# A change to a kernel

A Trainium2 kernel in Tile for eight cores. Each change is traced through the code before it is run; then its result is given, and at the end why.

## The inputs

From the reference program:

~~~python
kernel_name = 'mk_conv_preact_d4_conv_nhwc256_4b056c'
~~~

The reference program's inputs, by name, type and shape, before any split over the cores:

~~~text
x: bfloat16 [16, 64, 64, 256]
L0_conv_embeddings: bfloat16 [256, 1024]
L1_conv_Wf: bfloat16 [256, 32]
L1_conv_bf: bfloat16 [32]
L1_conv_Wg: bfloat16 [256, 32]
L1_conv_bg: bfloat16 [32]
L1_conv_Wh: bfloat16 [256, 256]
L1_conv_bh: bfloat16 [256]
L2_conv_w1: bfloat16 [256]
L2_conv_b1: bfloat16 [1]
L2_conv_w2: bfloat16 [256]
L2_conv_b2: bfloat16 [1]
L2_conv_w3: bfloat16 [256]
L2_conv_b3: bfloat16 [1]
L3_conv_w_qkv: bfloat16 [256, 384]
L3_conv_w_out: bfloat16 [128, 256]
L3_conv_b_out: bfloat16 [256]
L3_conv_gamma: bfloat16 [256]
L3_conv_beta: bfloat16 [256]
~~~

## The kernel

This version passes the check below.

~~~python
from concourse import bass, mybir
from concourse.libnrt import get_dma_mask_from_physical, logical_to_physical_core_id, PhysicalAddress, TRN2_NUM_CORES_PER_NODE
from concourse.masks import make_identity, make_block_diagonal
F32 = mybir.dt.float32
BF = mybir.dt.bfloat16
U32 = mybir.dt.uint32
ALU = mybir.AluOpType
ACT = mybir.ActivationFunctionType
AX = mybir.AxisListType
NSM = 2
NG = 8
NT = 4
NK = NG * NT
T = 512
C = 256
KC = 1024
GROUPS = [list(range(8))]
def input_shard_spec():
    return {"x": (("core_a", "core_b", "hbm"), None, None, None)}
def kernel(tc, ins, outs):
    nc = tc.nc
    V, S, G, PE = nc.vector, nc.scalar, nc.gpsimd, nc.tensor
    out = outs[0]
    with (
        tc.sbuf_pool(name="const", bufs=1) as cp,
        tc.sbuf_pool(name="work", bufs=2) as wp,
        tc.psum_pool(name="pss", bufs=2) as pss,
        tc.psum_pool(name="psm", bufs=3) as psm,
        tc.psum_pool(name="psf", bufs=1) as psf,
        tc.tile_pool(name="dram", bufs=1, space=bass.MemoryType.DRAM) as dp,
    ):
        def mm(shape, dt=F32):
            return psm.tile(shape, dt, name="mm", tag="mm")
        xs = []
        for s in range(NSM):
            xs.append([cp.tile([128, NT, C], BF, name=f"x{s}_{g}") for g in range(NG)])
        for s in range(NSM):
            xin = ins["x"][s].rearrange("a b c -> (a b) c").rearrange("(g t p) c -> g p t c", p=128, t=NT)
            for g in range(NG):
                nc.sync.dma_start(out=xs[s][g][:], in_=xin[g])
        ident = cp.tile([128, 128], BF, name="ident")
        make_identity(nc, ident[:])
        identf = cp.tile([128, 128], F32, name="identf")
        make_identity(nc, identf[:])
        onesf = cp.tile([128, 128], F32, name="onesf")
        V.memset(onesf[:], 1.0)
        onesb = cp.tile([128, 128], BF, name="onesb")
        V.memset(onesb[:], 1.0)
        halff = cp.tile([128, 128], F32, name="halff")
        V.memset(halff[:], -0.5)
        mhalf = cp.tile([128, 16], F32, name="mhalf")
        V.memset(mhalf[:], -0.5)
        bd8 = cp.tile([128, 128], F32, name="bd8")
        make_block_diagonal(nc, bd8[:], 8)
        bgrp = cp.tile([128, 128], F32, name="bgrp")
        V.tensor_scalar(bgrp[:], bd8[:], 1.0 / (8 * 4096), None, ALU.mult)
        bd32 = cp.tile([128, 128], F32, name="bd32")
        make_block_diagonal(nc, bd32[:], 32)
        bd32s = bd32[:].rearrange("p (h e) -> p h e", h=4)
        emb = cp.tile([128, 2, KC], BF, name="emb")
        nc.scalar.dma_start(out=emb[:], in_=ins["L0_conv_embeddings"].rearrange("(k p) n -> p k n", p=128))
        wfg = cp.tile([128, 2, 64], BF, name="wfg")
        wh0 = wp.tile([128, 2, C], BF, name="sc", bufs=2)
        w3 = cp.tile([128, 2, 3], BF, name="w3")
        wqkv = cp.tile([128, 2, 384], BF, name="wqkv")
        wout = cp.tile([128, C], BF, name="wout")
        bfg = cp.tile([64, 1], BF, name="bfg")
        bhb = cp.tile([128, C], BF, name="bhb")
        b3 = cp.tile([128, 3], BF, name="b3")
        gam = cp.tile([128, C], BF, name="gam")
        bet = cp.tile([128, C], BF, name="bet")
        brow0 = cp.tile([1, C], BF, name="brow0")
        with nc.allow_non_contiguous_dma(reason="small weight vectors"):
            q = nc.scalar
            q.dma_start(out=wfg[:, :, 0:32], in_=ins["L1_conv_Wf"].rearrange("(k p) n -> p k n", p=128))
            q.dma_start(out=wfg[:, :, 32:64], in_=ins["L1_conv_Wg"].rearrange("(k p) n -> p k n", p=128))
            q.dma_start(out=wh0[:], in_=ins["L1_conv_Wh"].rearrange("(k p) n -> p k n", p=128))
            q.dma_start(out=wqkv[:], in_=ins["L3_conv_w_qkv"].rearrange("(k p) n -> p k n", p=128))
            q.dma_start(out=wout[:], in_=ins["L3_conv_w_out"][:, :])
            for i in range(3):
                q.dma_start(out=w3[:, :, i:i + 1], in_=ins[f"L2_conv_w{i + 1}"].rearrange("(k p o) -> p k o", p=128, o=1))
                q.dma_start(out=b3[:, i:i + 1], in_=ins[f"L2_conv_b{i + 1}"].rearrange("(o n) -> o n", o=1).to_broadcast([128, 1]))
            q.dma_start(out=bfg[0:32, :], in_=ins["L1_conv_bf"].rearrange("(n o) -> n o", o=1))
            q.dma_start(out=bfg[32:64, :], in_=ins["L1_conv_bg"].rearrange("(n o) -> n o", o=1))
            for t, n in ((bhb, "L1_conv_bh"), (gam, "L3_conv_gamma"), (bet, "L3_conv_beta")):
                q.dma_start(out=t[:], in_=ins[n].rearrange("(o n) -> o n", o=1).to_broadcast([128, C]))
            q.dma_start(out=brow0[:], in_=ins["L3_conv_b_out"].rearrange("(o n) -> o n", o=1))
        nse = cp.tile([128, KC], F32, name="nse")
        for h in range(2):
            esq = wp.tile([128, 2, 512], F32, name="sc", bufs=2)
            V.tensor_tensor(esq[:], emb[:, :, h * 512:(h + 1) * 512], emb[:, :, h * 512:(h + 1) * 512], ALU.mult)
            ps = mm([128, 512])
            for ch in range(2):
                PE.matmul(ps[:], halff[:], esq[:, ch, :], start=ch == 0, stop=ch == 1)
            V.tensor_copy(nse[:, h * 512:(h + 1) * 512], ps[:])
        tab = dp.tile([KC, C], BF, name="tab")
        tabs = wp.tile([128, 8, C], BF, name="sc", bufs=2)
        for kb in range(8):
            ps = mm([128, C], BF)
            for ch in range(2):
                PE.transpose(ps[:, ch * 128:(ch + 1) * 128], emb[:, ch, kb * 128:(kb + 1) * 128], ident[:])
            S.copy(tabs[:, kb, :], ps[:])
        nc.sync.dma_start(out=tab[:, :].rearrange("(k p) c -> p k c", p=128), in_=tabs[:])
        wh = cp.tile([128, 2, C], BF, name="wh")
        V.tensor_scalar(wh[:], wh0[:], 0.5, None, ALU.mult)
        bh = cp.tile([128, 2, C], F32, name="bh")
        for i in range(2):
            V.tensor_scalar(bh[:, i, :], bhb[:], 0.5, None, ALU.mult)
        b3f = cp.tile([128, 3], F32, name="b3f")
        V.tensor_copy(b3f[:], b3[:])
        bfgf = cp.tile([64, 1], F32, name="bfgf")
        V.tensor_copy(bfgf[:], bfg[:])
        wcat = cp.tile([128, 2 * C], BF, name="wcat")
        wtmp = wp.tile([128, C], F32, name="sc", bufs=2)
        wmean = cp.tile([128, 1], F32, name="wmean")
        V.tensor_reduce(wmean[:], wout[:], AX.X, ALU.add)
        V.tensor_scalar(wmean[:], wmean[:], -1.0 / C, None, ALU.mult)
        V.tensor_scalar(wtmp[:], wout[:], wmean[:], None, ALU.add)
        V.tensor_copy(wcat[:, 0:C], wtmp[:])
        V.tensor_tensor(wcat[:, C:], wtmp[:], gam[:], ALU.mult)
        brow = cp.tile([1, 2 * C], BF, name="brow")
        btmp = cp.tile([1, C], F32, name="btmp")
        bmean = cp.tile([1, 1], F32, name="bmean")
        V.tensor_reduce(bmean[:], brow0[:], AX.X, ALU.add)
        V.tensor_scalar(bmean[:], bmean[:], -1.0 / C, None, ALU.mult)
        V.tensor_scalar(btmp[:], brow0[:], bmean[:], 0.25, ALU.add, ALU.mult)
        V.tensor_copy(brow[:, 0:C], btmp[:])
        V.tensor_tensor(brow[:, C:], btmp[:], gam[0:1, :], ALU.mult)
        attn = []
        zcol = []
        for i in range(2):
            a = cp.tile([128, NT, 128], BF, name=f"attn{i}")
            G.memset(a[:], 0.0)
            attn.append(a)
            a = cp.tile([128, NK, 128], BF, name=f"zcol{i}")
            V.memset(a[:], 0.0)
            zcol.append(a)
        vext = []
        for i in range(2):
            a = cp.tile([128, NT, 130], BF, name=f"vext{i}")
            V.memset(a[:, :, 128:130], 1.0)
            vext.append(a)
        def copy(eng, o, i):
            if eng == "v":
                V.tensor_copy(o, i)
            else:
                S.copy(o, i)
        def new_sg():
            return wp.tile([128, NG, 4], F32, name="sg", bufs=3)
        def square(xt, eng):
            sq = wp.tile([128, NT, C], BF, name="sq", bufs=2)
            if eng == "s":
                S.activation(sq[:], xt[:], ACT.Square)
            else:
                (V if eng == "v" else G).tensor_tensor(sq[:], xt[:], xt[:], ALU.mult)
            return sq
        def sums(sg, g, xt, sq, ceng="v"):
            st = mm([128, 2, 2])
            for k, src in enumerate((xt, sq)):
                for ch in range(2):
                    for t in range(NT):
                        PE.matmul(st[:, ch, k:k + 1], src[:, t, ch * 128:(ch + 1) * 128], onesb[:, 0:1],
                                  start=t == 0, stop=t == NT - 1)
            copy(ceng, sg[:, g, :], st[:].rearrange("p b c -> p (b c)"))
        def stat(sg, g, xt, eng, lag, ceng="v"):
            sq = square(xt, eng)
            for _ in range(lag):
                yield
            sums(sg, g, xt, sq, ceng)
            yield
        def stat_fin(d, key, sg):
            gp = mm([128, 4])
            for r in range(NG):
                PE.matmul(gp[:], bgrp[:], sg[:, r, :], start=r == 0, stop=r == NG - 1)
            mv = wp.tile([128, 2, 2], F32, name="mv", bufs=4)
            V.tensor_copy(mv[:].rearrange("p a b -> p (a b)"), gp[:])
            rs = wp.tile([128, 2], F32, name="rs", bufs=4)
            nm = wp.tile([128, 2], F32, name="nm", bufs=4)
            V.tensor_tensor(rs[:], mv[:, :, 0], mv[:, :, 0], ALU.mult)
            V.tensor_tensor(rs[:], mv[:, :, 1], rs[:], ALU.subtract)
            V.tensor_scalar(rs[:], rs[:], 0.0, 1e-5, ALU.max, ALU.add)
            G.tensor_tensor(rs[:], rs[:], mhalf[:, 0:2], ALU.pow)
            yield
            V.scalar_tensor_tensor(nm[:], mv[:, :, 0], -1.0, rs[:], ALU.mult, ALU.mult)
            d[key] = (rs, nm)
            yield
        def normT(xt, rn, eng, hold=None):
            rs, nm = rn
            ps = mm([128, 2, T], BF)
            for ch in range(2):
                for t in range(NT):
                    PE.transpose(ps[:, ch, t * 128:(t + 1) * 128], xt[:, t, ch * 128:(ch + 1) * 128], ident[:])
            if hold:
                u = wp.tile([128, 2, T], BF, name="uh", bufs=20)
            else:
                u = wp.tile([128, 2, T], BF, name="uT", bufs=2)
            for ch in range(2):
                if eng[ch] == "v":
                    V.tensor_scalar(u[:, ch, :], ps[:, ch, :], rs[:, ch:ch + 1], nm[:, ch:ch + 1], ALU.mult, ALU.add)
                else:
                    S.activation(u[:, ch, :], ps[:, ch, :], ACT.Identity, bias=nm[:, ch:ch + 1], scale=rs[:, ch:ch + 1])
            return u
        def l0_chunk(d, xt, g, wide, sq_eng, u_eng):
            if g == 0:
                d["u0"] = normT(xt[0], d["rn0"], u_eng)
                yield
            u = d["u0"]
            for t in range(NT):
                sc = wp.tile([128, KC], F32, name="sc", bufs=2)
                m = wp.tile([128, 2], F32, name="m", bufs=4)
                big = pss.tile([128, 2, T], F32, name="sp", tag="sp") if wide else None
                for h in range(2):
                    ps = big[:, h, :] if wide else mm([128, 512])[:]
                    for ch in range(2):
                        PE.matmul(ps, u[:, ch, t * 128:(t + 1) * 128], emb[:, ch, h * 512:(h + 1) * 512],
                                  start=ch == 0, stop=ch == 1)
                    if not wide:
                        V.tensor_tensor_reduce(sc[:, h * 512:(h + 1) * 512], ps, nse[:, h * 512:(h + 1) * 512], 1.0,
                                               -3.0e38 if h == 0 else m[:, 0:1], ALU.add, ALU.max, accum_out=m[:, h:h + 1])
                    if h == 0:
                        if t == 2 and g < NG - 1:
                            d["u0"] = normT(xt[g + 1], d["rn0"], u_eng)
                        if t == 1 and g > 0:
                            sums(d["s1"], g - 1, xt[g - 1], d["sq1"], "s" if wide else "v")
                    yield
                if wide:
                    V.tensor_tensor_reduce(sc[:], big[:].rearrange("p a b -> p (a b)"), nse[:], 1.0, -3.0e38,
                                           ALU.add, ALU.max, accum_out=m[:, 1:2])
                ix = wp.tile([128, 8], U32, name="ix", bufs=4)
                V.max_index(ix[:], m[:, 1:2].to_broadcast([128, 8]), sc[:])
                G.indirect_dma_start(out=xt[g][:, t, :], out_offset=None, in_=tab[:, :],
                                     in_offset=bass.IndirectOffsetOnAxis(ap=ix[:, 0:1], axis=0), compute_op=ALU.add)
                if t == 0 and g > 0:
                    d["sq1"] = square(xt[g - 1], sq_eng)
                yield
            if g == NG - 1:
                sq = square(xt[g], "s" if wide else sq_eng)
                yield
                yield
                sums(d["s1"], g, xt[g], sq)
                yield
        def l1_chunk(d, xt, g, wide, u_eng, sq_eng):
            u = normT(xt[g], d["rn1"], u_eng)
            yield
            fg = wp.tile([32, 2, T], BF, name="fg", bufs=2)
            ps = mm([64, T])
            for ch in range(2):
                PE.matmul(ps[:], wfg[:, ch, :], u[:, ch, :], start=ch == 0, stop=ch == 1)
            for k in range(2):
                S.activation(fg[:, k, :], ps[32 * k:32 * k + 32, :], ACT.Identity, bias=bfgf[32 * k:32 * k + 32, :])
            if not wide:
                yield
            h = wp.tile([128, NT, C], BF, name="h", bufs=3)
            big = pss.tile([128, NT, C], F32, name="sp", tag="sp") if wide else None
            for tp in range(2):
                ps = big[:, 2 * tp:2 * tp + 2, :] if wide else mm([128, 2, C])[:]
                for t in range(2):
                    for ch in range(2):
                        PE.matmul(ps[:, t, :], u[:, ch, (2 * tp + t) * 128:(2 * tp + t + 1) * 128], wh[:, ch, :],
                                  start=ch == 0, stop=ch == 1)
                if not wide:
                    V.tensor_tensor(h[:, 2 * tp:2 * tp + 2, :], ps, bh[:], ALU.add)
                    yield
            if wide:
                V.tensor_tensor(h[:], big[:], bh[:, 0:1, :].to_broadcast([128, NT, C]), ALU.add)
                yield
            sp = mm([128, NT, 64])
            for t in range(NT):
                for r in range(2):
                    o = t * 128 + r * 64
                    PE.matmul(sp[r * 64:(r + 1) * 64, t, :], fg[:, 1, o:o + 64], fg[:, 0, o:o + 64], start=True, stop=True)
            at = attn[g % 2]
            for r in range(2):
                sl = slice(r * 64, (r + 1) * 64)
                th = wp.tile([128, NT, 64], F32, name="th", bufs=2) if r == 0 else th
                S.activation(th[sl], sp[sl, :, :], ACT.Tanh, scale=0.5)
                G.tensor_scalar(at[sl, :, sl], th[sl], 1.0, None, ALU.add)
            yield
            big = pss.tile([128, NT, C], F32, name="sp", tag="sp") if wide else None
            for tp in range(2):
                ps = big[:, 2 * tp:2 * tp + 2, :] if wide else mm([128, 2, C])[:]
                for k in range(2):
                    t = 2 * tp + k
                    PE.matmul(ps[:, k, :], at[:, t, :], h[:, t, :], start=True, stop=True)
                if not wide:
                    V.tensor_tensor(xt[g][:, 2 * tp:2 * tp + 2, :], ps, xt[g][:, 2 * tp:2 * tp + 2, :], ALU.add)
                    yield
            if wide:
                V.tensor_tensor(xt[g][:], big[:], xt[g][:], ALU.add)
                yield
            yield from stat(d["s2"], g, xt[g], sq_eng, 1 if wide else 4)
        def pr_chunk(d, xt, g, u_eng):
            u = normT(xt[g], d["rn2"], u_eng, hold="u2")
            d["u2"].append(u)
            yield
            pp = mm([128, NT, 4])
            for t in range(NT):
                for ch in range(2):
                    PE.matmul(pp[:, t, 0:3], u[:, ch, t * 128:(t + 1) * 128], w3[:, ch, :], start=ch == 0, stop=ch == 1)
            V.tensor_tensor(d["av"][:, g * NT:(g + 1) * NT, :], pp[:, :, 0:3],
                            b3f[:].unsqueeze(1).to_broadcast([128, NT, 3]), ALU.add)
            yield
        def l2_prep(d, s):
            av = d["av"]
            gm = wp.tile([128, 2], F32, name="gm")
            V.tensor_reduce(gm[:, 0:1], av[:, :, 0], AX.X, ALU.max)
            V.tensor_reduce(gm[:, 1:2], av[:, :, 0], AX.X, ALU.min)
            V.tensor_scalar(gm[:, 1:2], gm[:, 1:2], -1.0, None, ALU.mult)
            ncl = zcol[0]
            V.memset(ncl[:, :, 6:9], 1.0)
            ra = wp.tile([128, NK, 1], F32, name="ra")
            a0 = av[:, :, 0:1]
            V.tensor_copy(ncl[:, :, 0:3], a0.to_broadcast([128, NK, 3]))
            V.tensor_tensor(ra[:], a0, ncl[:, :, 0:1], ALU.subtract)
            V.tensor_copy(ncl[:, :, 3:5], ra[:].to_broadcast([128, NK, 2]))
            V.tensor_tensor(ncl[:, :, 5:6], ra[:], ncl[:, :, 3:4], ALU.subtract)
            yield
            pt = mm([2, 128])
            PE.transpose(pt[:], gm[:], identf[:])
            g4 = wp.tile([2, 1], F32, name="g4")
            V.tensor_reduce(g4[:], pt[:], AX.X, ALU.max)
            d4 = wp.tile([2, 2], F32, name="d4")
            V.tensor_scalar(d4[:], identf[0:2, 0:2], g4[:], None, ALU.mult)
            nr = wp.tile([128, NK, 128], BF, name="nr")
            d["nr"] = nr
            for h in range(4):
                pn = mm([128, 8, 128], BF)
                for j in range(8):
                    PE.transpose(pn[:, j, :], ncl[:, 8 * h + j, :], ident[:])
                copy("sv"[h % 2], nr[:, 8 * h:8 * h + 8, :], pn[:])
                yield
            pb = mm([128, 2])
            PE.matmul(pb[:], onesf[0:2, :], d4[:], start=True, stop=True)
            ex = wp.tile([128, 2], F32, name="ex")
            V.tensor_copy(ex[:], pb[:])
            tcq = wp.tile([128, NK, 2], F32, name="tcq")
            V.tensor_copy(tcq[:, :, 0], av[:, :, 1])
            pm = wp.tile([128, NK], F32, name="pm")
            V.tensor_scalar(pm[:], av[:, :, 1], ex[:, 0:1], -1.0, ALU.mult, ALU.mult)
            V.scalar_tensor_tensor(tcq[:, :, 1], av[:, :, 1], ex[:, 1:2], pm[:], ALU.mult, ALU.min)
            mcl = zcol[1]
            mc6 = mcl[:, :, 0:12].rearrange("p n (k j) -> p n k j", j=6)
            rt = wp.tile([128, NK, 2], F32, name="rt")
            V.tensor_copy(mc6[:, :, :, 0], tcq[:])
            V.tensor_tensor(rt[:], tcq[:], mc6[:, :, :, 0], ALU.subtract)
            V.tensor_copy(mc6[:, :, :, 1], rt[:])
            V.tensor_tensor(mc6[:, :, :, 2], rt[:], mc6[:, :, :, 1], ALU.subtract)
            V.tensor_copy(mcl[:, :, 3:5], mcl[:, :, 0:2])
            V.tensor_copy(mcl[:, :, 5:6], mcl[:, :, 0:1])
            xc = wp.tile([128, NK, 4], BF, name="xc")
            V.tensor_copy(xc[:, :, 0:1], av[:, :, 2:3])
            V.tensor_tensor(xc[:, :, 1:2], av[:, :, 2:3], xc[:, :, 0:1], ALU.subtract)
            V.memset(xc[:, :, 2:4], 1.0)
            d["xc"] = xc
            yield
            d["mr"] = []
            for g in range(NG):
                pq = mm([128, T], BF)
                for t in range(NT):
                    PE.transpose(pq[:, t * 128:(t + 1) * 128], mcl[:, g * NT + t, :], ident[:])
                mr = wp.tile([128, T], BF, name="mr", bufs=11)
                copy("vs"[g % 2] if s == 0 else "v", mr[:], pq[:])
                d["mr"].append(mr)
                if g == 0 or s == 1:
                    yield
            yield
        def l2_sim(d, g, i):
            sp = pss.tile([128, 2, T], F32, name="sp", tag="sp")
            j, jj = divmod(i, 2)
            for k in range(2):
                q = 2 * jj + k
                PE.matmul(sp[:, k, :], d["nr"][:, NT * j + q, :], d["mr"][g][:], start=True, stop=True)
            return sp
        def l2_exp(sp):
            e = wp.tile([128, 2, T], BF, name="e", bufs=3)
            S.activation(e[:], sp[:], ACT.Exp)
            return e
        def l2_red(d, fp, e, i):
            j, jj = divmod(i, 2)
            for k in range(2):
                q = 2 * jj + k
                for mb in range(NT):
                    first = i == 0 and k == 0 and mb == 0
                    last = i == 15 and k == 1 and mb == NT - 1
                    PE.matmul(fp[:, mb, 0:3], e[:, k, mb * 128:(mb + 1) * 128], d["xc"][:, NT * j + q, 0:3],
                              start=first, stop=last, skip_group_check=True)
        def l2_tail(d, xt, u, g, fs):
            nu = wp.tile([128, NT], F32, name="nu")
            V.tensor_tensor(nu[:], fs[:, :, 0], fs[:, :, 1], ALU.add)
            V.reciprocal(fs[:, :, 2], fs[:, :, 2])
            V.tensor_tensor(nu[:], nu[:], fs[:, :, 2], ALU.mult)
            yield
            gt = wp.tile([128, NT], F32, name="gt")
            S.activation(gt[:], nu[:], ACT.Tanh, scale=0.5)
            yield
            V.tensor_scalar(gt[:], gt[:], 0.5, 0.5, ALU.mult, ALU.add)
            for tp in range(2):
                ps = mm([128, 2, C])
                for k in range(2):
                    t = 2 * tp + k
                    for ch in range(2):
                        PE.matmul(ps[:, k, ch * 128:(ch + 1) * 128], u[:, ch, t * 128:(t + 1) * 128], ident[:],
                                  start=True, stop=True)
                for k in range(2):
                    t = 2 * tp + k
                    V.scalar_tensor_tensor(xt[:, t, :], ps[:, k, :], gt[:, t:t + 1], xt[:, t, :], ALU.mult, ALU.add)
                yield
            yield from stat(d["s3"], g, xt, "g", 6)
        def p1_chunk(d, xt, g, u_eng):
            u = normT(xt[g], d["rn3"], u_eng, hold="u3")
            d["u3"].append(u)
            G.tensor_tensor(xt[g][:], xt[g][:], bet[:].unsqueeze(1).to_broadcast([128, NT, C]), ALU.add)
            yield
            kt = mm([128, T])
            for ch in range(2):
                PE.matmul(kt[:], wqkv[:, ch, 128:256], u[:, ch, :], start=ch == 0, stop=ch == 1)
            V.tensor_reduce(d["kmx"][:, g:g + 1], kt[:], AX.X, ALU.max)
            yield
        def kfin(d):
            km = wp.tile([128, 1], BF, name="km")
            V.tensor_reduce(km[:], d["kmx"][:], AX.X, ALU.max)
            kf = wp.tile([128, 1], F32, name="kf")
            V.tensor_copy(kf[:], km[:])
            nd = wp.tile([128, 128], BF, name="nd")
            V.tensor_scalar(nd[:], ident[:], kf[:], -1.0, ALU.mult, ALU.mult)
            d["nd"] = nd
            yield
        def p2_chunk(d, g, ve_eng, qt_eng, wide):
            u, nd, acc = d["u3"][g], d["nd"], d["acc"]
            qp = mm([128, NT * 4, 32])
            for t in range(NT):
                for ch in range(2):
                    PE.matmul(qp[:, 4 * t:4 * t + 4, :], u[:, ch, t * 128:(t + 1) * 128], wqkv[:, ch, 0:128], start=ch == 0, stop=ch == 1)
            qm = wp.tile([128, NT * 4, 1], F32, name="qm")
            V.tensor_reduce(qm[:, :, 0], qp[:], AX.X, ALU.max)
            qd = wp.tile([128, NT * 4, 32], F32, name="qd")
            V.tensor_tensor(qd[:], qp[:], qm[:].to_broadcast([128, NT * 4, 32]), ALU.subtract)
            yield
            kp = mm([128, NT, 128])
            for t in range(NT):
                for ch in range(2):
                    PE.matmul(kp[:, t, :], u[:, ch, t * 128:(t + 1) * 128], wqkv[:, ch, 128:256], start=ch == 0, stop=False)
                PE.matmul(kp[:, t, :], onesb[:], nd[:], start=False, stop=True)
            qe = wp.tile([128, NT * 4, 32], BF, name="qe")
            S.activation(qe[:], qd[:], ACT.Exp)
            ke = wp.tile([128, NT, 128], BF, name="ke")
            S.activation(ke[:], kp[:], ACT.Exp)
            yield
            vp = mm([128, NT, 128])
            for t in range(NT):
                for ch in range(2):
                    PE.matmul(vp[:, t, :], u[:, ch, t * 128:(t + 1) * 128], wqkv[:, ch, 256:384], start=ch == 0, stop=ch == 1)
            ve = vext[g % 2]
            copy(ve_eng, ve[:, :, 0:128], vp[:])
            qs = wp.tile([128, NT * 4, 1], F32, name="qs")
            V.tensor_reduce(qs[:, :, 0], qe[:], AX.X, ALU.add)
            V.reciprocal(qs[:], qs[:])
            qn = wp.tile([128, NT * 4, 32], BF, name="qn")
            G.tensor_tensor(qn[:], qe[:], qs[:].to_broadcast([128, NT * 4, 32]), ALU.mult)
            yield
            cx = mm([128, 129])
            for t in range(NT):
                PE.matmul(cx[:], ke[:, t, :], ve[:, t, 0:129], start=t == 0, stop=t == NT - 1)
            if g == 0:
                V.tensor_copy(acc[:], cx[:])
            else:
                V.tensor_tensor(acc[:], cx[:], acc[:], ALU.add)
            yield
            pq = mm([128, T], BF)
            qf = qn[:].rearrange("p (t h) d -> p t (h d)", t=NT)
            for t in range(NT):
                PE.transpose(pq[:, t * 128:(t + 1) * 128], qf[:, t, :], ident[:])
            qt = wp.tile([128, T], BF, name="qt", bufs=NG)
            copy(qt_eng, qt[:], pq[:])
            d["qt"].append(qt)
            yield
        def l3_mat(d):
            acc = d["acc"]
            rk = wp.tile([128, 1], F32, name="rk")
            V.reciprocal(rk[:], acc[:, 128:129])
            c1 = wp.tile([128, 128], F32, name="c1")
            V.tensor_scalar(c1[:], acc[:, 0:128], rk[:], 32.0 ** -0.5, ALU.mult, ALU.mult)
            cb = wp.tile([128, 128], BF, name="cb")
            V.tensor_tensor(cb[:], c1[:], bd32[:], ALU.mult)
            yield
            pt = mm([128, 128], BF)
            PE.transpose(pt[:], cb[:], ident[:])
            ct = wp.tile([128, 128], BF, name="ct")
            V.tensor_copy(ct[:], pt[:])
            yield
            pm = mm([128, 2 * C])
            PE.matmul(pm[:], ct[:], wcat[:], start=True, stop=False)
            PE.matmul(pm[:], onesb[0:1, :], brow[:], start=False, stop=True)
            ms = wp.tile([128, 2 * C], BF, name="ms")
            V.tensor_copy(ms[:], pm[:])
            d["ms"] = ms
            yield
        def p3_chunk(d, xt, s, g, wide):
            qt, ms = d["qt"][g], d["ms"]
            mva = wp.tile([128, NT, 2], F32, name="mva")
            for tp in range(2):
                ps = mm([128, 2, C])
                for k in range(2):
                    t = 2 * tp + k
                    PE.matmul(ps[:, k, :], qt[:, t * 128:(t + 1) * 128], ms[:, 0:C], start=True, stop=True)
                for k in range(2):
                    t = 2 * tp + k
                    bs = wp.tile([128, 6], F32, name="bs", bufs=4)
                    V.bn_stats(bs[:], ps[:, k, :])
                    V.bn_aggr(mva[:, t, :], bs[:])
                if not wide:
                    yield
            rl = wp.tile([128, NT], F32, name="rl", bufs=3)
            V.tensor_scalar(rl[:], mva[:, :, 1], 1e-3, None, ALU.add)
            G.tensor_tensor(rl[:], rl[:], mhalf[:, 0:NT], ALU.pow)
            yield
            big = pss.tile([128, NT, C], F32, name="sp", tag="sp") if wide else None
            for tp in range(2):
                ps = big[:, 2 * tp:2 * tp + 2, :] if wide else mm([128, 2, C])[:]
                for k in range(2):
                    t = 2 * tp + k
                    PE.matmul(ps[:, k, :], qt[:, t * 128:(t + 1) * 128], ms[:, C:], start=True, stop=True)
                for k in range(2):
                    t = 2 * tp + k
                    V.scalar_tensor_tensor(xt[g][:, t, :], ps[:, k, :], rl[:, t:t + 1], xt[g][:, t, :], ALU.mult, ALU.add)
                if not wide:
                    yield
            yield
            send(s, g, xt[g][:].rearrange("p t c -> p (t c)"))
            yield
        def send(s, g, ot):
            st = [wp.tile([128, NT * C], BF, name="uh", bufs=20) for _ in range(7)]
            with tc.collective(replica_groups=GROUPS, shared_outs=[t[:] for t in st], sems=1, stream="o", alternate_barrier_sems=True) as cc:
                (recv,) = cc.sems
                for arm in tc.SwitchCoreId([mybir.EngineType.Pool]):
                    r = arm.logical % 8
                    first = (arm.logical - r) % TRN2_NUM_CORES_PER_NODE
                    phys = [logical_to_physical_core_id(first + i, arm.node_id_4, trn_type="TRN2") for i in range(8)]
                    pa = PhysicalAddress.from_phys(phys[0])
                    if r != 0:
                        cc.remote_dma(st[r - 1][:], ot, remote_sem=recv, pid=pa.pnc, routing_id=arm.pa.rid,
                                      dma_engine_mask=get_dma_mask_from_physical(phys[r], phys[0]))
                    else:
                        inc = sum(bin(get_dma_mask_from_physical(p, phys[0])).count("1") for p in phys[1:])
                        cc.wait_entry_barrier(synchronizes=[t[:] for t in st])
                        cc.wait_inc(recv, inc, acquire=[t[:] for t in st])
            with tc.If(nc.sync.partition_id() == 0):
                for r in range(8):
                    dst = out[NSM * r + s].rearrange("a b c -> (a b) c").rearrange("(g t p) c -> g p t c", p=128, t=NT)[g]
                    src = ot if r == 0 else st[r - 1][:]
                    nc.sync.dma_start(out=dst, in_=src.rearrange("p (t c) -> p t c", c=C))
        def stagger(gens, lag):
            gens = list(gens)
            live, nxt, wait = [], 0, 0
            while live or nxt < len(gens):
                if nxt < len(gens) and wait <= 0:
                    live.append(gens[nxt])
                    nxt += 1
                    wait = lag
                wait -= 1
                for x in list(live):
                    try:
                        next(x)
                    except StopIteration:
                        live.remove(x)
                yield
        def front(s, d, fast):
            xt = xs[s]
            d["s1"], d["s2"] = new_sg(), new_sg()
            d["u2"] = []
            d["av"] = wp.tile([128, NK, 3], F32, name="av")
            for g in range(NG):
                yield from l0_chunk(d, xt, g, fast, "g", "ss" if fast else "vv")
            yield from stat_fin(d, "rn1", d["s1"])
            yield from stagger([l1_chunk(d, xt, g, fast, "ss", "s" if fast else "g") for g in range(NG)], 1 if fast else 5)
            yield from stat_fin(d, "rn2", d["s2"])
            yield from stagger([pr_chunk(d, xt, g, "vs") for g in range(NG)], 1)
            yield from l2_prep(d, s)
        def s0(s, d, eng):
            sg = new_sg()
            yield from stagger([stat(sg, g, xs[s][g], eng[g % len(eng)], 1) for g in range(NG)], 1)
            yield from stat_fin(d, "rn0", sg)
        def mid(s, d):
            d["s3"] = new_sg()
            sims, es, tails = {}, {}, []
            total = NG * 16
            fp = None
            for i in range(total + 2):
                if i == 0:
                    sims[0] = l2_sim(d, 0, 0)
                if i + 1 < total:
                    sims[i + 1] = l2_sim(d, *divmod(i + 1, 16))
                if i < total:
                    es[i] = l2_exp(sims.pop(i))
                k = i - 1
                if 0 <= k < total:
                    g, n = divmod(k, 16)
                    if n == 0:
                        fp = psf.tile([128, NT, 4], F32, name="fp", tag="fp")
                    l2_red(d, fp, es.pop(k), n)
                    if n == 15:
                        fs = wp.tile([128, NT, 3], F32, name="fs")
                        V.tensor_copy(fs[:], fp[:, :, 0:3])
                        tails.append(l2_tail(d, xs[s][g], d["u2"][g], g, fs))
                for x in list(tails):
                    try:
                        next(x)
                    except StopIteration:
                        tails.remove(x)
                yield
            while tails:
                for x in list(tails):
                    try:
                        next(x)
                    except StopIteration:
                        tails.remove(x)
                yield
            yield from stat_fin(d, "rn3", d["s3"])
        def back(s, d, wide):
            xt = xs[s]
            d["u3"], d["qt"] = [], []
            d["kmx"] = wp.tile([128, NG], F32, name="kmx")
            d["acc"] = wp.tile([128, 129], F32, name="acc")
            yield from stagger([p1_chunk(d, xt, g, "ss" if wide else "vv") for g in range(NG)], 1)
            yield from kfin(d)
            e = "s" if wide else "v"
            yield from stagger([p2_chunk(d, g, e, e, wide) for g in range(NG)], 2 if wide else 3)
            yield from l3_mat(d)
            yield from stagger([p3_chunk(d, xt, s, g, wide) for g in range(NG)], 1 if wide else 4)
        def run(gen):
            for _ in gen:
                pass
        def weave(main, n_main, fill, n_fill):
            a = b = 0
            fill_live = True
            for _ in main:
                a += 1
                while fill_live and b * n_main < a * n_fill:
                    try:
                        next(fill)
                        b += 1
                    except StopIteration:
                        fill_live = False
            run(fill)
            print("weave", a, b)
        ET = mybir.EngineType
        with tc.manual_schedule(engines={ET.PE, ET.Activation, ET.DVE, ET.Pool}):
            da, db = {}, {}
            run(s0(0, da, "vs"))
            side = s0(1, db, "g")
            for n, _ in enumerate(front(0, da, True)):
                if n > 100:
                    next(side, None)
            run(side)
            weave(mid(0, da), 140, front(1, db, False), 130)
            weave(mid(1, db), 140, back(0, da, False), 75)
            run(back(1, db, True))
~~~

## The check

Each version is built for the chip and then run in the instruction-level simulator with its race detector on. The run must end, and the outputs must be finite and agree with the reference within bounds. A version can fail by a data race, a semaphore race, a deadlock, NaN or inf, wrong values, a read of memory that it has not written, or a refusal by the build. The simulator fills memory that was never written with NaN and refuses most reads of bytes that still belong to an earlier tile. Tile gives a tile its slot at its first write; tiles of one tag take their slots in the order in which the code first writes them, while other ready work may be reordered; a deadlock over slots is found when the kernel is built. The race detector takes semaphore waits and drains, with what follows from them, as order. Queue order serves between TensorE's matmuls and transposes, except in the row-tile case below; on another engine it does not order a compute instruction's write after an earlier compute instruction's read, whatever the distance. It also counts as data races, when nothing orders them, two engines on one PSUM bank and 32-partition quadrant, reads included; two matmuls from different row tiles of one tiling mode into one bank and quadrant; and two Pool instructions in which different Q7 cores both read or both write the same 16 partitions, the cores being counted from each operand's start partition. A wait on an engine's compute instruction covers its earlier compute instructions. Most reads of SBUF or PSUM bytes last written under another tensor's name are refused, padding included.

## Change 1, to the kernel above

~~~diff
--- before.py
+++ after.py
@@ -14,6 +14,7 @@
 T = 512
 C = 256
 KC = 1024
+WARM = 48
 GROUPS = [list(range(8))]
 def input_shard_spec():
     return {"x": (("core_a", "core_b", "hbm"), None, None, None)}
@@ -40,12 +41,37 @@
                 nc.sync.dma_start(out=xs[s][g][:], in_=xin[g])
         ident = cp.tile([128, 128], BF, name="ident")
         make_identity(nc, ident[:])
+        onesb = cp.tile([128, 128], BF, name="onesb")
+        V.memset(onesb[:], 1.0)
+        def copy(eng, o, i):
+            if eng == "v":
+                V.tensor_copy(o, i)
+            else:
+                S.copy(o, i)
+        def new_sg():
+            return wp.tile([128, NG, 4], F32, name="sg", bufs=3)
+        def square(xt, eng):
+            sq = wp.tile([128, NT, C], BF, name="sq", bufs=2)
+            if eng == "s":
+                S.activation(sq[:], xt[:], ACT.Square)
+            else:
+                (V if eng == "v" else G).tensor_tensor(sq[:], xt[:], xt[:], ALU.mult)
+            return sq
+        def sums(sg, g, xt, sq, ceng="v"):
+            st = mm([128, 2, 2, WARM])
+            for k, src in enumerate((xt, sq)):
+                for ch in range(2):
+                    for t in range(NT):
+                        PE.matmul(st[:, ch, k, :], src[:, t, ch * 128:(ch + 1) * 128], onesb[:, 0:WARM],
+                                  start=t == 0, stop=t == NT - 1)
+            copy(ceng, sg[:, g, :], st[:, :, :, 0:1].rearrange("p b c o -> p (b c o)"))
+        sg0 = new_sg()
+        for g in range(NG):
+            sums(sg0, g, xs[0][g], square(xs[0][g], "vs"[g % 2]))
         identf = cp.tile([128, 128], F32, name="identf")
         make_identity(nc, identf[:])
         onesf = cp.tile([128, 128], F32, name="onesf")
         V.memset(onesf[:], 1.0)
-        onesb = cp.tile([128, 128], BF, name="onesb")
-        V.memset(onesb[:], 1.0)
         halff = cp.tile([128, 128], F32, name="halff")
         V.memset(halff[:], -0.5)
         mhalf = cp.tile([128, 16], F32, name="mhalf")
@@ -60,7 +86,7 @@
         emb = cp.tile([128, 2, KC], BF, name="emb")
         nc.scalar.dma_start(out=emb[:], in_=ins["L0_conv_embeddings"].rearrange("(k p) n -> p k n", p=128))
         wfg = cp.tile([128, 2, 64], BF, name="wfg")
-        wh0 = wp.tile([128, 2, C], BF, name="sc", bufs=2)
+        wh0 = wp.tile([128, 2, C], BF, name="sc", bufs=3)
         w3 = cp.tile([128, 2, 3], BF, name="w3")
         wqkv = cp.tile([128, 2, 384], BF, name="wqkv")
         wout = cp.tile([128, C], BF, name="wout")
@@ -87,14 +113,14 @@
             q.dma_start(out=brow0[:], in_=ins["L3_conv_b_out"].rearrange("(o n) -> o n", o=1))
         nse = cp.tile([128, KC], F32, name="nse")
         for h in range(2):
-            esq = wp.tile([128, 2, 512], F32, name="sc", bufs=2)
+            esq = wp.tile([128, 2, 512], F32, name="sc", bufs=3)
             V.tensor_tensor(esq[:], emb[:, :, h * 512:(h + 1) * 512], emb[:, :, h * 512:(h + 1) * 512], ALU.mult)
             ps = mm([128, 512])
             for ch in range(2):
                 PE.matmul(ps[:], halff[:], esq[:, ch, :], start=ch == 0, stop=ch == 1)
             V.tensor_copy(nse[:, h * 512:(h + 1) * 512], ps[:])
         tab = dp.tile([KC, C], BF, name="tab")
-        tabs = wp.tile([128, 8, C], BF, name="sc", bufs=2)
+        tabs = wp.tile([128, 8, C], BF, name="sc", bufs=3)
         for kb in range(8):
             ps = mm([128, C], BF)
             for ch in range(2):
@@ -111,7 +137,7 @@
         bfgf = cp.tile([64, 1], F32, name="bfgf")
         V.tensor_copy(bfgf[:], bfg[:])
         wcat = cp.tile([128, 2 * C], BF, name="wcat")
-        wtmp = wp.tile([128, C], F32, name="sc", bufs=2)
+        wtmp = wp.tile([128, C], F32, name="sc", bufs=3)
         wmean = cp.tile([128, 1], F32, name="wmean")
         V.tensor_reduce(wmean[:], wout[:], AX.X, ALU.add)
         V.tensor_scalar(wmean[:], wmean[:], -1.0 / C, None, ALU.mult)
@@ -133,35 +159,13 @@
             G.memset(a[:], 0.0)
             attn.append(a)
             a = cp.tile([128, NK, 128], BF, name=f"zcol{i}")
-            V.memset(a[:], 0.0)
+            G.memset(a[:], 0.0)
             zcol.append(a)
         vext = []
         for i in range(2):
             a = cp.tile([128, NT, 130], BF, name=f"vext{i}")
             V.memset(a[:, :, 128:130], 1.0)
             vext.append(a)
-        def copy(eng, o, i):
-            if eng == "v":
-                V.tensor_copy(o, i)
-            else:
-                S.copy(o, i)
-        def new_sg():
-            return wp.tile([128, NG, 4], F32, name="sg", bufs=3)
-        def square(xt, eng):
-            sq = wp.tile([128, NT, C], BF, name="sq", bufs=2)
-            if eng == "s":
-                S.activation(sq[:], xt[:], ACT.Square)
-            else:
-                (V if eng == "v" else G).tensor_tensor(sq[:], xt[:], xt[:], ALU.mult)
-            return sq
-        def sums(sg, g, xt, sq, ceng="v"):
-            st = mm([128, 2, 2])
-            for k, src in enumerate((xt, sq)):
-                for ch in range(2):
-                    for t in range(NT):
-                        PE.matmul(st[:, ch, k:k + 1], src[:, t, ch * 128:(ch + 1) * 128], onesb[:, 0:1],
-                                  start=t == 0, stop=t == NT - 1)
-            copy(ceng, sg[:, g, :], st[:].rearrange("p b c -> p (b c)"))
         def stat(sg, g, xt, eng, lag, ceng="v"):
             sq = square(xt, eng)
             for _ in range(lag):
@@ -170,8 +174,9 @@
             yield
         def stat_fin(d, key, sg):
             gp = mm([128, 4])
-            for r in range(NG):
-                PE.matmul(gp[:], bgrp[:], sg[:, r, :], start=r == 0, stop=r == NG - 1)
+            sf = wp.tile([128, 4], F32, name="sf")
+            V.tensor_reduce(sf[:], sg[:].rearrange("p g k -> p k g"), AX.X, ALU.add)
+            PE.matmul(gp[:], bgrp[:], sf[:], start=True, stop=True)
             mv = wp.tile([128, 2, 2], F32, name="mv", bufs=4)
             V.tensor_copy(mv[:].rearrange("p a b -> p (a b)"), gp[:])
             rs = wp.tile([128, 2], F32, name="rs", bufs=4)
@@ -191,7 +196,7 @@
                 for t in range(NT):
                     PE.transpose(ps[:, ch, t * 128:(t + 1) * 128], xt[:, t, ch * 128:(ch + 1) * 128], ident[:])
             if hold:
-                u = wp.tile([128, 2, T], BF, name="uh", bufs=20)
+                u = wp.tile([128, 2, T], BF, name="uh", bufs=19)
             else:
                 u = wp.tile([128, 2, T], BF, name="uT", bufs=2)
             for ch in range(2):
@@ -200,13 +205,20 @@
                 else:
                     S.activation(u[:, ch, :], ps[:, ch, :], ACT.Identity, bias=nm[:, ch:ch + 1], scale=rs[:, ch:ch + 1])
             return u
+        def l0_index(d):
+            if "pend" in d:
+                xt, t, m, sc = d.pop("pend")
+                ix = wp.tile([128, 8], U32, name="ix", bufs=4)
+                V.max_index(ix[:], m[:, 1:2].to_broadcast([128, 8]), sc[:])
+                G.indirect_dma_start(out=xt[:, t, :], out_offset=None, in_=tab[:, :],
+                                     in_offset=bass.IndirectOffsetOnAxis(ap=ix[:, 0:1], axis=0), compute_op=ALU.add)
         def l0_chunk(d, xt, g, wide, sq_eng, u_eng):
             if g == 0:
                 d["u0"] = normT(xt[0], d["rn0"], u_eng)
                 yield
             u = d["u0"]
             for t in range(NT):
-                sc = wp.tile([128, KC], F32, name="sc", bufs=2)
+                sc = wp.tile([128, KC], F32, name="sc", bufs=3)
                 m = wp.tile([128, 2], F32, name="m", bufs=4)
                 big = pss.tile([128, 2, T], F32, name="sp", tag="sp") if wide else None
                 for h in range(2):
@@ -218,22 +230,23 @@
                         V.tensor_tensor_reduce(sc[:, h * 512:(h + 1) * 512], ps, nse[:, h * 512:(h + 1) * 512], 1.0,
                                                -3.0e38 if h == 0 else m[:, 0:1], ALU.add, ALU.max, accum_out=m[:, h:h + 1])
                     if h == 0:
-                        if t == 2 and g < NG - 1:
+                        if t == 1 and g < NG - 1:
                             d["u0"] = normT(xt[g + 1], d["rn0"], u_eng)
-                        if t == 1 and g > 0:
+                        if t == 3 and g > 0:
                             sums(d["s1"], g - 1, xt[g - 1], d["sq1"], "s" if wide else "v")
                     yield
                 if wide:
                     V.tensor_tensor_reduce(sc[:], big[:].rearrange("p a b -> p (a b)"), nse[:], 1.0, -3.0e38,
                                            ALU.add, ALU.max, accum_out=m[:, 1:2])
-                ix = wp.tile([128, 8], U32, name="ix", bufs=4)
-                V.max_index(ix[:], m[:, 1:2].to_broadcast([128, 8]), sc[:])
-                G.indirect_dma_start(out=xt[g][:, t, :], out_offset=None, in_=tab[:, :],
-                                     in_offset=bass.IndirectOffsetOnAxis(ap=ix[:, 0:1], axis=0), compute_op=ALU.add)
-                if t == 0 and g > 0:
+                l0_index(d)
+                d["pend"] = (xt[g], t, m, sc)
+                if t == 2 and g > 0:
                     d["sq1"] = square(xt[g - 1], sq_eng)
                 yield
             if g == NG - 1:
+                l0_index(d)
+                yield
+                yield
                 sq = square(xt[g], "s" if wide else sq_eng)
                 yield
                 yield
@@ -347,11 +360,13 @@
             V.tensor_tensor(mc6[:, :, :, 2], rt[:], mc6[:, :, :, 1], ALU.subtract)
             V.tensor_copy(mcl[:, :, 3:5], mcl[:, :, 0:2])
             V.tensor_copy(mcl[:, :, 5:6], mcl[:, :, 0:1])
-            xc = wp.tile([128, NK, 4], BF, name="xc")
+            xcf = wp.tile([128, NK * 4 + WARM], BF, name="xc")
+            xc = xcf[:, 0:NK * 4].rearrange("p (n k) -> p n k", k=4)
+            V.memset(xcf[:, NK * 4:], 0.0)
             V.tensor_copy(xc[:, :, 0:1], av[:, :, 2:3])
             V.tensor_tensor(xc[:, :, 1:2], av[:, :, 2:3], xc[:, :, 0:1], ALU.subtract)
             V.memset(xc[:, :, 2:4], 1.0)
-            d["xc"] = xc
+            d["xc"] = xcf
             yield
             d["mr"] = []
             for g in range(NG):
@@ -382,7 +397,7 @@
                 for mb in range(NT):
                     first = i == 0 and k == 0 and mb == 0
                     last = i == 15 and k == 1 and mb == NT - 1
-                    PE.matmul(fp[:, mb, 0:3], e[:, k, mb * 128:(mb + 1) * 128], d["xc"][:, NT * j + q, 0:3],
+                    PE.matmul(fp[:, mb, :], e[:, k, mb * 128:(mb + 1) * 128], d["xc"][:, 4 * (NT * j + q):4 * (NT * j + q) + WARM],
                               start=first, stop=last, skip_group_check=True)
         def l2_tail(d, xt, u, g, fs):
             nu = wp.tile([128, NT], F32, name="nu")
@@ -495,7 +510,7 @@
             V.tensor_copy(ms[:], pm[:])
             d["ms"] = ms
             yield
-        def p3_chunk(d, xt, s, g, wide):
+        def p3_var(d, g, wide):
             qt, ms = d["qt"][g], d["ms"]
             mva = wp.tile([128, NT, 2], F32, name="mva")
             for tp in range(2):
@@ -508,12 +523,14 @@
                     bs = wp.tile([128, 6], F32, name="bs", bufs=4)
                     V.bn_stats(bs[:], ps[:, k, :])
                     V.bn_aggr(mva[:, t, :], bs[:])
-                if not wide:
-                    yield
-            rl = wp.tile([128, NT], F32, name="rl", bufs=3)
+                yield
+            rl = wp.tile([128, NT], F32, name="rl", bufs=NG + 1)
             V.tensor_scalar(rl[:], mva[:, :, 1], 1e-3, None, ALU.add)
             G.tensor_tensor(rl[:], rl[:], mhalf[:, 0:NT], ALU.pow)
-            yield
+            d["rl"].append(rl)
+            yield
+        def p3_out(d, xt, s, g, wide):
+            qt, ms, rl = d["qt"][g], d["ms"], d["rl"][g]
             big = pss.tile([128, NT, C], F32, name="sp", tag="sp") if wide else None
             for tp in range(2):
                 ps = big[:, 2 * tp:2 * tp + 2, :] if wide else mm([128, 2, C])[:]
@@ -522,14 +539,19 @@
                     PE.matmul(ps[:, k, :], qt[:, t * 128:(t + 1) * 128], ms[:, C:], start=True, stop=True)
                 for k in range(2):
                     t = 2 * tp + k
-                    V.scalar_tensor_tensor(xt[g][:, t, :], ps[:, k, :], rl[:, t:t + 1], xt[g][:, t, :], ALU.mult, ALU.add)
+                    if wide and k == 0:
+                        y = wp.tile([128, C], BF, name="y", bufs=3)
+                        S.activation(y[:], ps[:, k, :], ACT.Copy, scale=rl[:, t:t + 1])
+                        V.tensor_tensor(xt[g][:, t, :], y[:], xt[g][:, t, :], ALU.add)
+                    else:
+                        V.scalar_tensor_tensor(xt[g][:, t, :], ps[:, k, :], rl[:, t:t + 1], xt[g][:, t, :], ALU.mult, ALU.add)
                 if not wide:
                     yield
             yield
             send(s, g, xt[g][:].rearrange("p t c -> p (t c)"))
             yield
         def send(s, g, ot):
-            st = [wp.tile([128, NT * C], BF, name="uh", bufs=20) for _ in range(7)]
+            st = [wp.tile([128, NT * C], BF, name="uh", bufs=19) for _ in range(7)]
             with tc.collective(replica_groups=GROUPS, shared_outs=[t[:] for t in st], sems=1, stream="o", alternate_barrier_sems=True) as cc:
                 (recv,) = cc.sems
                 for arm in tc.SwitchCoreId([mybir.EngineType.Pool]):
@@ -558,7 +580,7 @@
                     nxt += 1
                     wait = lag
                 wait -= 1
-                for x in list(live):
+                for x in live[::-1]:
                     try:
                         next(x)
                     except StopIteration:
@@ -596,7 +618,7 @@
                 if 0 <= k < total:
                     g, n = divmod(k, 16)
                     if n == 0:
-                        fp = psf.tile([128, NT, 4], F32, name="fp", tag="fp")
+                        fp = psf.tile([128, NT, WARM], F32, name="fp", tag="fp")
                     l2_red(d, fp, es.pop(k), n)
                     if n == 15:
                         fs = wp.tile([128, NT, 3], F32, name="fs")
@@ -621,12 +643,14 @@
             d["u3"], d["qt"] = [], []
             d["kmx"] = wp.tile([128, NG], F32, name="kmx")
             d["acc"] = wp.tile([128, 129], F32, name="acc")
-            yield from stagger([p1_chunk(d, xt, g, "ss" if wide else "vv") for g in range(NG)], 1)
+            yield from stagger([p1_chunk(d, xt, g, "vs" if wide else "vv") for g in range(NG)], 1)
             yield from kfin(d)
             e = "s" if wide else "v"
             yield from stagger([p2_chunk(d, g, e, e, wide) for g in range(NG)], 2 if wide else 3)
             yield from l3_mat(d)
-            yield from stagger([p3_chunk(d, xt, s, g, wide) for g in range(NG)], 1 if wide else 4)
+            d["rl"] = []
+            yield from stagger([p3_var(d, g, wide) for g in range(NG)], 1 if wide else 3)
+            yield from stagger([p3_out(d, xt, s, g, wide) for g in range(NG)], 1 if wide else 4)
         def run(gen):
             for _ in gen:
                 pass
@@ -646,10 +670,10 @@
         ET = mybir.EngineType
         with tc.manual_schedule(engines={ET.PE, ET.Activation, ET.DVE, ET.Pool}):
             da, db = {}, {}
-            run(s0(0, da, "vs"))
+            run(stat_fin(da, "rn0", sg0))
             side = s0(1, db, "g")
             for n, _ in enumerate(front(0, da, True)):
-                if n > 100:
+                if n > 104:
                     next(side, None)
             run(side)
             weave(mid(0, da), 140, front(1, db, False), 130)
~~~

### Trace

**Step 1. Hunks in order.**
- `WARM = 48` is added.
- `onesb`, `copy`, `new_sg`, `square` and `sums` move up. `sums` uses `st` [128,2,2,48] in tag `mm`. `sg0` is built in the prologue (tags `sg`, `sq`, `mm`).
- Tag `sc` goes from 2 to 3 buffers, and `uh` from 20 to 19.
- The `zcol` memsets move to Pool.
- `stat_fin` reduces `sg` to `sf` on DVE, then runs one matmul.
- `l0_index` defers the index and gather by one `t`. The next-tile `normT` moves to t==1, `square` to t==2 and `sums` to t==3.
- `xcf` has 176 columns, and `l2_red` streams 48 of them into `fp` [128,4,48].
- `p3_chunk` splits into `p3_var` (now yielding after each `tp`) and `p3_out`. `rl` has 9 buffers and `y` 3.
- `stagger` walks `live[::-1]`, newest first.
- `back` runs the two stages separately with `d["rl"]`, and the wide `p1` engines become "vs".
- The `n > 104` threshold replaces 100.

**Step 2. `sums`.** `st` holds 192 fp32 = 768 B, which is one bank. Each (ch, k) group runs t=0..3 to its end before the next `start` clears the bank's bits, so no open partial sum is lost. The rhs `onesb[:, 0:48]` is written by its memset, now placed ahead. The copy takes column 0 of each 48 as four values at stride 48.

**Step 3. `l2_red` bounds.** The chunk index is NT*j+q = 2i+k, at most 31, so the last read is columns 124..171 of 176. Who writes them? Columns 0..127 come from the two value writes and `V.memset(xc[:, :, 2:4], 1.0)`; 128..175 come from `V.memset(xcf[:, NK * 4:], 0.0)`. `fp` is 768 B. Only the first matmul has start, and the other `mb` regions find clear bits and overwrite, as the Trainium skill's PSUM page describes. `fs` takes columns 0:3, so the extra columns are harmless.

**Step 4. Deferred gather.** For g=0: t=0 stores `pend`. At t=1 the new score is written, then t=0 is indexed. Two `sc` are live out of 3, and two `m` out of 4. At g=1, t=0, the pending (xt[0], t=3) is issued. `square(xt[0])` comes at t==2 and `sums` at t==3, both after all four gathers. The final `l0_index(d)` precedes the last square. `uT` has the current and next tile, two slots. All ordered.

**Step 5. Threshold.** Layer 0 now yields 13 + 7·12 + 5 = 102, and `stat_fin` 2 more, giving 104. `side` starts inside layer 1, as intended.

**Step 6. SBUF space.** Growth is sc +4096, uh −2048, y +1536, xc +192, rl +192, sf +64, about +4.0 KiB. With 32-byte rounding, the constants come to 75,872 B (x 32,768, zcol 16,384, emb and nse 8,192, the rest 18,528). The work pool comes to 136,736 B (uh 38,912, nr 16,384, sc 12,288, mr 11,264, qt 8,192, e and h 12,288, the rest 37,408). The sum is 212,608 B against about 212,800. It fits by about 200 B, a narrow margin.

**Step 7. `uh` at 19.** Worst residence is 8 `u2` plus 8 `u3` = 16. During `back(0)` sends, at most 8 `u2` leave at least 11 slots for a group of 7. Enough.

**Step 8. Newest-first in layer 1, wide, lag 1.** Iteration i runs normT(i), then h and fg of i−1, attention of i−2, output of i−3, square of i−4, sums of i−5. Is `h` (3 slots) enough? h(i−1) is written while i−2 and i−3 remain: exactly 3. `fg` has i−1 and i−2: 2 of 2. `uT` has i and i−1: 2 of 2. `attn[g % 2]` is rewritten two iterations after its write, and read one after.

`sq` has 2 slots, shared with `side`. `square(B_j)` on Pool may meet two live tiles, but the release is `sums(B_{j-1})` on PE, whose inputs and queue predecessors all lie earlier in the code. Pool waits and PE proceeds; no cycle. The ACT square has the same shape with `sums(i-5)`.

**Step 9. `p2_chunk`, wide, lag 2.** `ke` (written step 1, read step 3) and `qn` (step 2, step 4) each reach two live of two. The `acc` copy by g=0 still comes first. Closed.

**Step 10. `p3_var`, wide, lag 1.** `mva = wp.tile([128, NT, 2], F32, name="mva")` names no bufs, so the pool's `bufs=2` applies. Chunk steps are now: step 0 is tp=0 with `V.bn_aggr(mva[:, t, :], bs[:])`; step 1 is tp=1; step 2 is `V.tensor_scalar(rl[:], mva[:, :, 1], 1e-3, ...)`. By hand:
- Iteration 0: g0 step 0 writes mva0, slot 1.
- Iteration 1: g1 step 0 writes mva1, slot 2; then g0 step 1 completes mva0.
- Iteration 2: `live[::-1]` gives g2 first. Its `bn_aggr` is the first write of mva2. Then come g1 step 1 and g0 step 2, the last read of mva0.

Can mva2 get a slot? mva0 is released only by g0's `tensor_scalar`, and mva1 only by g1's in iteration 3. Both are DVE instructions placed later in the code than mva2's `bn_aggr`, itself on DVE. Unlike the `sq` case in step 8, waiter and releaser share one queue. `tc.manual_schedule(engines={... ET.DVE ...})` covers this code and, by its name and engine list, keeps DVE in written order. `bn_aggr` of g2 then waits for an instruction behind itself: a cycle.

In the narrow call (lag 3), g reaches step 2 before g+1 starts, so `back(0, da, False)` is safe. The fault sits in `run(back(1, db, True))`. The old code ran both `tp` in one step and walked oldest first, so no more than two were live.

**Step 11. Remaining places.** `p3_out`: `S.activation(y..., ACT.Copy, scale=rl)` reads PSUM and writes SBUF, legal; `y` is consumed by the next DVE add. `rl` has 9 slots for 8 live. `zcol` memset on Pool targets SBUF, legal.

**Step 12. Weighing.** The `mva` cycle holds whenever DVE follows code order, and would be met when the kernel is built. The body of `manual_schedule` is not printed; a free reordering of DVE would be the only escape. The narrow SBUF margin is a lesser risk. The forecast is a slot deadlock on `mva` at g2 of the wide `p3_var`.

Verdict before the run: it deadlocks (chance of passing: 10 in 100).

### Result

The version deadlocked.

~~~text
concourse.bass_interp.DeadlockException: Deadlock detected!
Tile mm_14263 (needed by I-14264, InstMatmult from kernel.py::520) is waiting for a slot of tag 'mm' (without tag= or offset=, a tile's tag is its name) of pool 'psm' (bufs=3); all of that tag's slots are held by mm_14232, mm_14241, mm_14254.
Tile mva_14231 (needed by I-14237, InstBNStatsAggregate from kernel.py::525) is waiting for a slot of tag 'mva' (without tag= or offset=, a tile's tag is its name) of pool 'work' (bufs=2); all of that tag's slots are held by mva_14202, mva_14212.
If the tiles on a line above must be live at the same time, raise bufs= for their tag or give some of them another tag.
Core 0, ins I-14239, InstBNStats from kernel.py::524 deadlocked waiting for instruction I-14237, InstBNStatsAggregate from kernel.py::525 to start in instruction I-14239
Core 0, ins I-14240, InstBNStatsAggregate from kernel.py::525 deadlocked waiting for instruction I-14239, InstBNStats from kernel.py::524 to complete in instruction I-14240
Core 0, ins I-14245, InstBNStats from kernel.py::524 deadlocked waiting for instruction I-14239, InstBNStats from kernel.py::524 to start in instruction I-14245
Core 0, ins I-14245, InstBNStats from kernel.py::524 deadlocked waiting for instruction I-14240, InstBNStatsAggregate from kernel.py::525 to start in instruction I-14245
Core 0, ins I-14246, InstBNStatsAggregate from kernel.py::525 deadlocked waiting for instruction I-14245, InstBNStats from kernel.py::524 to complete in instruction I-14246
Core 0, ins I-14248, InstBNStats from kernel.py::524 deadlocked waiting for instruction I-14245, InstBNStats from kernel.py::524 to start in instruction I-14248
Core 0, ins I-14251, InstTensorScalarPtr from kernel.py::528 deadlocked waiting for instruction I-14249, InstBNStatsAggregate from kernel.py::525 to start in instruction I-14251
Core 0, ins I-14252, InstTensorTensor from concourse/k
~~~

## Trying a fix

Step 10 found this fault: mva_14202 and mva_14212 are g0's and g1's, mva_14231 is g2's, waited for by I-14237. The bn_stats behind it never run, so the three mm slots stay held too. Three tiles of mva must be live, so the tag needs three buffers.

~~~diff
--- before.py
+++ after.py
@@ -513,5 +513,5 @@
         def p3_var(d, g, wide):
             qt, ms = d["qt"][g], d["ms"]
-            mva = wp.tile([128, NT, 2], F32, name="mva")
+            mva = wp.tile([128, NT, 2], F32, name="mva", bufs=3)
             for tp in range(2):
                 ps = mm([128, 2, C])
~~~

At lag 1 g2 takes the third slot; g3's first write comes after g0's tensor_scalar, so three slots suffice for every later chunk. The mm tiles are then read and freed within their steps. The third buffer adds 32 B per partition, leaving most of the margin counted in step 6. A fault in p3_out, in the sends or in the race check could still have been hidden, which is the main doubt. Chance of passing: 77 in 100.

The patched version passed the check.

The run confirms that three buffers cure the fault: the patched version builds, ends and passes, though it was not run on a chip. The first `mva` write of a third chunk now finds a slot, so the release behind it can come. Nothing of the change is given up, and no added order or other place to mend shows. That the tiles belong to g0, g1 and g2 of the wide call is read from the code, since the message names no call.

## Why change 1 failed

The deciding rule comes from the message and the code: a first write waits for a slot, and a release placed later on the same ordered engine cannot come. Before the change a wide chunk did both `tp` and the `rl` scale in one step, and `stagger` walked oldest first. Each tile of `mva` was thus released before the next chunk's first write, which kept the default `bufs=2` safe.

On a chip. The build stops while the instructions are being ordered, so no program exists and nothing reaches a chip.

The trace in hindsight. The forecast was right. Step 10 decided it, with the correct third chunk, tile and releasing instruction.

Step 10 rested on the unprinted body of `manual_schedule`; "keeps DVE in written order" was inferred from its name and engine list. The deadlock bears that out, since in it DVE instructions wait for earlier ones to start.

The patched version passed with one more 32-byte slot, so the narrow space margin of step 6 is no fault. The `sq` doubt of step 8 is settled too, since those lines are the same in the patched version.

To carry over. When a staged generator gains a yield, its lag changes or its stagger starts walking newest first, recount for each tile the chunks alive between first write and last read, including tiles that take the pool's default `bufs`. Where they outnumber the slots, check whether the releasing instruction, or anything that it waits for, sits behind the waiting one on an engine kept in written order.
